# A change to a kernel

A Trainium2 kernel in Tile. Each change is traced through the code before it is run; then its result is given, and at the end why.

## The inputs

From the reference program:

~~~python
kernel_name = 'mk_xattn_ffn_d2_seqx_r4_82c9ed'
~~~

The reference program's inputs, by name, type and shape:

~~~text
x: float32 [16, 128, 512]
ctx_2048: float32 [16, 128, 512]
pos_BxS2: int32 [16, 128]
itok_BxS_4096_4607: int32 [16, 128]
L0_xattn_ln_w: float32 [512]
L0_xattn_ln_b: float32 [512]
L0_xattn_wq: float32 [2048, 512]
L0_xattn_wq_scale: float32 []
L0_xattn_q_in_scale: float32 [512]
L0_xattn_wqx: float32 [2048, 512]
L0_xattn_wqx_scale: float32 []
L0_xattn_qx_in_scale: float32 [512]
L0_xattn_wk: float32 [1024, 512]
L0_xattn_wk_scale: float32 []
L0_xattn_k_in_scale: float32 [512]
L0_xattn_wv: float32 [1024, 512]
L0_xattn_wv_scale: float32 []
L0_xattn_v_in_scale: float32 [512]
L0_xattn_w_kv_x: float32 [2048, 512]
L0_xattn_qln_w: float32 [128]
L0_xattn_qln_b: float32 [128]
L0_xattn_kln_w: float32 [128]
L0_xattn_kln_b: float32 [128]
L0_xattn_qxln_w: float32 [128]
L0_xattn_qxln_b: float32 [128]
L0_xattn_kxln_w: float32 [128]
L0_xattn_kxln_b: float32 [128]
L0_xattn_wproj: float32 [512, 4096]
L0_xattn_proj_w_scale: float32 []
L0_xattn_proj_in_scale: float32 []
L0_xattn_proj_smooth: float32 [4096]
L0_ffn_Wg: float32 [512, 8]
L0_ffn_w1: float32 [8, 512, 2048]
L0_ffn_w2: float32 [8, 2048, 512]
L1_xattn_Wq: float32 [2048, 512]
L1_xattn_Wk: float32 [512, 512]
L1_xattn_Wv: float32 [512, 512]
L1_xattn_Wo: float32 [512, 2048]
L1_xattn_q_norm_w: float32 [128]
L1_xattn_k_norm_w: float32 [128]
L1_ffn_router_w: float32 [8, 512]
L1_ffn_w1: float32 [8, 704, 512]
L1_ffn_w2: float32 [8, 512, 352]
~~~

## The kernel

This version passes the check below. Parts that the changes do not touch are left out, as marked.

~~~python
# ... lines 1 to 4 stand in the diff
from concourse import mybir
from concourse.ap import dram_disjoint_views
from concourse.masks import make_identity
from concourse._compat import with_exitstack
F32 = mybir.dt.float32
BF16 = mybir.dt.bfloat16
I32 = mybir.dt.int32
U32 = mybir.dt.uint32
U16 = mybir.dt.uint16
F32R = mybir.dt.float32r
AF = mybir.ActivationFunctionType
ALU = mybir.AluOpType
AX = mybir.AxisListType
PSUM = bass.MemoryType.PSUM
DRAM = bass.MemoryType.DRAM
P = 128
NB = 16
D = 512
NC = D // P
NH = 16
G0 = 8
G1 = 4
E = 8
SPAN = NB * P
CAP = 640
NBLK0 = CAP // P
SUMS = SPAN + CAP
FF0 = 2048
FF1 = 352
W_UNITS = 16
KEPT_UNITS = {"w1": 4, "w2": 6}
# ... lines 36 to 41 stand in the diff
SCALE = float(np.float32(1.0 / np.sqrt(128.0)))
TWO_PI = float(2.0 * np.pi)
TWO_PI_A = 6.28125
TWO_PI_B = float(np.float32(TWO_PI - TWO_PI_A))
TWO_PI_C = float(TWO_PI - TWO_PI_A - TWO_PI_B)
ROUND = 12582912.0
V_LNW, V_LNB, V_INS, V_SMOOTH, V_QLN, V_SCALARS, V_END = 0, 4, 8, 24, 56, 64, 70
QLN_W, QLN_B, KLN_W, KLN_B, QXLN_W, QXLN_B, KXLN_W, KXLN_B = range(V_QLN, V_QLN + 8)
S_WQ, S_WK, S_WV, S_WQX, S_PROJ_W, S_PROJ_IN = range(V_SCALARS, V_SCALARS + 6)
class InOrder:
    def __init__(self, tc, engine):
        self.tc, self.engine = tc, engine
    def __getattr__(self, name):
        call = getattr(self.engine, name)
        def emit(*args, **kwargs):
            return self.tc.keep_in_program_order(call(*args, **kwargs))
        return emit
class Engines:
    def __init__(self, tc, nc):
        self.tensor, self.vector = InOrder(tc, nc.tensor), InOrder(tc, nc.vector)
        self.scalar, self.gpsimd = InOrder(tc, nc.scalar), InOrder(tc, nc.gpsimd)
        self.sync = nc.sync
class Ops:
    def __init__(self, nc, tc, const):
        self.nc, self.tc, self.uid = nc, tc, 0
        self.ident = self.t(const, [P, P], F32, "ident")
        make_identity(nc, self.ident)
        self.ones = self.t(const, [P, P], F32, "ones")
        nc.gpsimd.memset(self.ones, 1.0)
        self.ones_b = self.t(const, [P, P], BF16, "ones_b")
        nc.gpsimd.memset(self.ones_b, 1.0)
        self.before_b = self.t(const, [P, P], BF16, "before_b")
        nc.gpsimd.affine_select(
            out=self.before_b, in_=self.ones_b, pattern=[[1, P]], compare_op=ALU.is_gt,
            fill=0.0, base=0, channel_multiplier=-1,
        )
        self.iota = self.t(const, [P, P], F32, "iota")
        nc.gpsimd.iota(
            self.iota, pattern=[[1, P]], base=0, channel_multiplier=0,
            allow_small_or_imprecise_dtypes=True,
        )
        self.tok = self.t(const, [P, NB], F32, "tok")
        nc.gpsimd.iota(
            self.tok, pattern=[[P, NB]], base=0, channel_multiplier=1,
            allow_small_or_imprecise_dtypes=True,
        )
        self.tok1 = self.t(const, [P, NB], F32, "tok1")
        nc.gpsimd.iota(
            self.tok1, pattern=[[P, NB]], base=1, channel_multiplier=1,
            allow_small_or_imprecise_dtypes=True,
        )
        self.mhalf = self.t(const, [P, 16], F32, "mhalf")
        nc.gpsimd.memset(self.mhalf, -0.5)
    def t(self, pool, shape, dt, tag, bufs=None):
        self.uid += 1
        return pool.tile(shape, dt, name=f"{tag}_{self.uid}", tag=tag, bufs=bufs)
    def rsqrt(self, out, in_):
        self.nc.gpsimd.tensor_tensor(out, in_, self.mhalf[:, : in_.shape[1]], ALU.pow)
    def ln_stats(self, pool, in_, eps):
        nc = self.nc
        st = self.t(pool, [P, 6], F32, "ln_st", 2)
        mv = self.t(pool, [P, 2], F32, "ln_mv", 2)
        nc.vector.bn_stats(st, in_)
        nc.vector.bn_aggr(mv, st)
        rs = self.t(pool, [P, 1], F32, "ln_rs", 2)
        nc.vector.tensor_scalar(rs, mv[:, 1:2], eps, None, ALU.add)
        return mv, rs
    def layernorm(self, pool, out, in_, eps):
        mv, rs = self.ln_stats(pool, in_, eps)
        self.rsqrt(rs, rs)
        self.nc.vector.tensor_scalar(out, in_, mv[:, 0:1], rs, ALU.subtract, ALU.mult)
    def transpose4(self, psum, in_, n=4):
        ps = self.t(psum, [P, n, P], F32, "tr")
        for c in range(n):
            self.nc.tensor.transpose(ps[:, c, :], in_[:, c * P : (c + 1) * P], self.ident)
        return ps
class Router:
    def __init__(self, ops, pool, x_dram, w, probs, hi_first, rows, turned):
        nc = ops.nc
        self.ops, self.pool, self.x_dram = ops, pool, x_dram
# ... lines 122 to 133 left out
        nc.vector.tensor_scalar(self.base, ops.iota[:, :E], float(SPAN), None, ALU.mult)
class Routing:
    def __init__(self, router, j, x, work, psum):
        self.r, self.j, self.x, self.work, self.psum = router, j, x, work, psum
    def tile(self, shape, dt, tag, bufs):
        return self.r.ops.t(self.work, shape, dt, tag, bufs)
# ... lines 140 to 150 left out
    def turn(self):
        self.ps = self.r.ops.transpose4(self.psum, self.xn)
    def turned(self):
        self.xT = self.tile([P, NC, P], F32, *self.r.turned)
        self.r.ops.nc.scalar.copy(self.xT, self.ps)
    def logits(self):
        r = self.r
        self.pl = r.ops.t(self.psum, [P, D], F32, "mm")
        for c in range(NC):
            r.ops.nc.tensor.matmul(
                self.pl[:, :E], self.xT[:, c, :], r.w[:, c, :], start=(c == 0), stop=(c == NC - 1)
# ... lines 162 to 183 left out
    def choice(self):
# ... lines 185 to 201 left out
        for k in range(2):
            nc.vector.tensor_scalar(
                oh[:, k, :], r.ops.iota[:, :E], ex[:, k : k + 1], None, ALU.is_equal
# ... lines 205 to 213 left out
    def ranks(self):
        ops = self.r.ops
        self.pp = ops.t(self.psum, [P, D], F32, "mm")
        ops.nc.tensor.matmul(self.pp[:, :E], ops.before_b, self.mask, start=True, stop=False)
        ops.nc.tensor.matmul(self.pp[:, :E], ops.ones_b, self.r.macc, start=False, stop=True)
    def slots(self):
# ... lines 220 to 234 left out
        si = self.tile([P, 3, 2], I32, "r_si", 2)
# ... lines 236 to 240 left out
    def parts(self):
        first, second = (1, 0) if self.r.hi_first else (0, 1)
        if not hasattr(self, "one"):
            self.one = self.tile([P, 2, P], F32R, "r_one", 1)
            self.two = self.tile([P, 2, 3 * P], F32R, "r_two", 1)
        return [[self.lohi[:, i, k : k + 1] for i in (first, second)] for k in range(2)]
    def onehots(self):
        r, nc, iota = self.r, self.r.ops.nc, self.r.ops.iota
        for k, (a, b) in enumerate(self.parts()):
            nc.vector.tensor_scalar(self.one[:, k, :], iota, a, None, ALU.is_equal)
            nc.vector.tensor_scalar(
                self.two[:, k, :P], iota, b, r.ops.tok1[:, self.j : self.j + 1], ALU.is_equal,
                ALU.mult,
            )
    def weighted(self):
        nc = self.r.ops.nc
        engine = nc.vector if self.j >= NB - 2 else nc.gpsimd
        for k, (_, b) in enumerate(self.parts()):
            for i in range(2):
                engine.tensor_scalar(
                    self.two[:, k, (i + 1) * P : (i + 2) * P], self.r.ops.iota, b,
                    self.halves[:, i, k : k + 1], ALU.is_equal, ALU.mult,
                )
    def entry(self):
        r = self.r
        self.pt = r.ops.t(self.psum, [P, D], F32, "mm")
        for k in range(2):
            r.ops.nc.tensor.matmul(
                self.pt[:, : 3 * P], self.one[:, k, :], self.two[:, k, :],
# ... lines 270 to 276 left out
def project(ops, psum, xT, w, cols):
    ps = ops.t(psum, [P, D], F32, "mm")
    for c in range(NC):
        ops.nc.tensor.matmul(
            ps, xT[:, c, :], w[:, c, cols], start=(c == 0), stop=(c == NC - 1)
        )
    return ps
# ... lines 284 to 287 left out
BANKS0 = {"mm": 3, "tr": 2, "sc": 1, "pv": 1, "po": 1}
# ... lines 289 to 291 left out
ORDER = (
# ... lines 293 to 318 left out
def heads(a):
    return a.rearrange("p (h d) -> p h d", d=P)
class Layer0:
    def __init__(self, ops, tc, args, x_dram, vec, router, small, wpool, work, dram, banks, kept_pool, ahead):
        self.plain, self.tc = ops.nc, tc
        self.kept_pool, self.ahead = kept_pool, ahead
        ops.nc = Engines(tc, ops.nc)
        nc, t = ops.nc, ops.t
        self.ops, self.args, self.x_dram, self.vec, self.router = ops, args, x_dram, vec, router
        self.wpool, self.work, self.banks = wpool, work, banks
# ... lines 329 to 332 left out
        self.rin = t(small, [P, 16], F32, "rin")
        nc.vector.reciprocal(self.rin, vec[:, V_INS : V_INS + 16])
        self.rsm = t(small, [P, 32], F32, "rsm")
        nc.vector.reciprocal(self.rsm, vec[:, V_SMOOTH : V_SMOOTH + 32])
        self.ws2 = t(small, [P, 4], F32, "ws2")
# ... lines 338 to 340 left out
        self.pscale = t(small, [P, 1], F32, "pscale")
# ... lines 342 to 345 left out
        self.lw = t(small, [P, 8], F32, "lw")
        for i, (col, scale, by) in enumerate((
# ... lines 348 to 350 left out
        )):
            s = 1.0 if scale is None else vec[:, scale : scale + 1]
            nc.vector.tensor_scalar(
                self.lw[:, i : i + 1], vec[:, col : col + 1], s, by, ALU.mult, ALU.mult
# ... lines 355 to 367 left out
    def place(self, quarter, what, dt):
        tag = self.places(what)
        self.units[tag] -= 1
        bufs = KEPT_UNITS.get(tag, W_UNITS)
        return self.ops.t(self.wpool if tag == "w" else self.kept_pool, [P, 2, D], dt, tag, bufs)
    def places(self, what):
        return {"k": "w1", "q0": "w2"}.get(what, "w")
    def pieces_of(self, quarter, what):
        n = NC if self.is_pair(quarter, what) else NC // 2
# ... lines 377 to 392 left out
    def mean(self, w):
        nc = self.ops.nc
        m = self.ops.t(self.wpool, [P, 4], F32, "mean", 8)
        nc.vector.tensor_reduce(m, heads(w), AX.X, ALU.add)
        nc.vector.tensor_scalar(m, m, 1.0 / P, None, ALU.mult)
        return m
    def centre(self, engine, w, m):
        engine.tensor_tensor(
            heads(w), heads(w), m.unsqueeze(2).to_broadcast([P, 4, P]), ALU.subtract
        )
    def prepare(self, quarter, what, i, centre=None):
        ops, nc, t = self.ops, self.ops.nc, self.ops.t
# ... lines 405 to 445 left out
        if ins is not None:
# ... lines 447 to 456 left out
    def find_low(self, quarter, what, i, raw, low):
        ops, nc, t, key = self.ops, self.ops.nc, self.ops.t, (quarter, what)
        made = {}
        def add():
            if key not in self.low:
                self.low[key] = t(self.wpool, [P, NC], F32, "low", 4)
# ... lines 463 to 466 left out
        def total():
            made["ps"] = t(self.banks, [P, D], F32, "mm")
            nc.tensor.matmul(made["ps"][:, :NC], ops.ones, self.low[key], start=True, stop=True)
        def say():
            made["sum"] = t(self.wpool, [P, 1], F32, "low_sum", 4)
            nc.vector.tensor_reduce(made["sum"], made["ps"][:, :NC], AX.X, ALU.add)
            made["any"] = t(self.wpool, [P, 1], I32, "low_any", 4)
            nc.vector.tensor_scalar(made["any"], made["sum"], 0.0, None, ALU.not_equal)
        def register():
            loads, values = self.plain.values_load_multi_w_load_instructions(
                made["any"][0:1, :], engines=(mybir.EngineType.PE,), min_val=0, max_val=1,
                skip_runtime_bounds_check_because="it is the result of a comparison",
            )
            for load in loads:
                self.tc.keep_in_program_order(load)
            self.any_low[key] = values[0]
        def added():
            add()
            self.adds[key] = self.adds.get(key, 0) + 1
            if self.adds[key] == NC:
# ... lines 487 to 502 left out
    def piece_step(self, name, n):
        step, slot = name[1], (name[2], n)
        if step == "l":
            first = self.raws and self.raws[0][0] == 0
            if self.raws and (name[2] == "a" or first or name[2] == "b" and n < 2 * NB):
# ... lines 508 to 517 left out
    def refill(self):
        seen = set()
        for piece in self.pieces:
# ... lines 521 to 523 left out
            plain = what == "v" and not pair
            if tag not in seen and self.units[tag] and (plain or piece in self.made):
# ... lines 526 to 533 left out
        if plain:
# ... lines 535 to 558 left out
    def project(self, n, xT, what):
        quarter = n // NB
        ops, nc = self.ops, self.ops.nc
        ps = ops.t(self.banks, [P, D], F32, "mm")
        pair = self.is_pair(quarter, what)
        ws = [(u, i) for u in self.weight(quarter, what) for i in range(2)]
        for at, (u, i) in enumerate(ws):
            c = at // 2 if pair else at
            nc.tensor.matmul(
                ps, xT[:, c, :], u[:, i, :], start=(at == 0), stop=(at == len(ws) - 1)
            )
        self.used(n, what)
        return ps
    def squares(self, ps):
# ... lines 573 to 575 left out
        for h in range(4):
            nc.scalar.activation(
                sq, ps[:, h * P : (h + 1) * P], AF.Square, accum_out=ss[:, h : h + 1]
# ... lines 579 to 585 left out
    def head_scale(self, ps, rs, tag):
        out = self.ops.t(self.work, [P, D], F32, tag, 1 if tag == "kn" else 2)
        self.ops.nc.vector.tensor_tensor(
            heads(out), heads(ps), rs.unsqueeze(2).to_broadcast([P, 4, P]), ALU.mult
        )
        return out
    def affine(self, pt, col, tag, bufs):
        out = self.ops.t(self.work, [P, 4, P], F32, tag, bufs)
        self.ops.nc.scalar.activation(
            out, pt, AF.Identity, bias=self.lw[:, col + 1 : col + 2],
            scale=self.lw[:, col : col + 1],
# ... lines 597 to 608 left out
    def load(self, n):
        ops, nc, t, work, s = self.ops, self.ops.nc, self.ops.t, self.work, self.at[n]
# ... lines 611 to 614 left out
        if QUARTERS[quarter][0] == 1:
            s["xk"] = t(work, [P, NC, P], F32, "xk", 2)
            nc.sync.dma_start(out=s["xk"], in_=self.args["ctxT"][b])
        else:
            s["xk"] = t(work, [P, NC, P], F32R, "xk", 2)
            self.fetch("k", b, s["xk"])
        if quarter in (1, 2):
            s["lnT"] = t(work, [P, NC, P], F32, "lnT", 2)
            nc.sync.dma_start(out=flat(s["lnT"]), in_=self.kept["lnT"][b])
        if quarter in (1, 3):
            s["xq"] = t(work, [P, NC, P], F32R, "xq", 3)
            self.fetch("q" if quarter == 3 else "qx", b, s["xq"])
    def load_v(self, n):
        ops, t, s = self.ops, self.ops.t, self.at[n]
        quarter, b = divmod(n, NB)
        if QUARTERS[quarter][0] == 1:
            s["xv"] = t(self.work, [P, NC, P], F32, "xv", 2)
            ops.nc.sync.dma_start(out=s["xv"], in_=self.args["ctxT"][b])
        else:
            s["xv"] = t(self.work, [P, NC, P], F32R, "xv", 2)
# ... lines 635 to 639 left out
        self.ops.nc.sync.dma_start(out=x, in_=old)
    def fetch(self, kind, b, out):
        self.ops.nc.sync.dma_start(out=flat(out).bitcast(F32), in_=self.kept[kind][b])
    def step(self, name, n):
        ops, nc, t, work = self.ops, self.ops.nc, self.ops.t, self.work
# ... lines 645 to 651 left out
        if name in STEP_NAMES:
            if quarter == 3:
                if name == "rn1":
                    s["job"] = Routing(self.router, b, s["xr"], work, self.banks)
# ... lines 656 to 679 left out
        elif name == "trK":
            s["k_tr"] = ops.transpose4(self.banks, s["kn"])
# ... lines 682 to 693 left out
        elif name == "xr":
            x = s["xr"]
            nc.vector.scalar_tensor_tensor(x, s["po"], self.pscale, x, ALU.mult, ALU.add)
            nc.sync.dma_start(out=self.x_dram[b], in_=x)
    def norm_step(self, name, b, s):
        ops, nc, t, vec, x = self.ops, self.ops.nc, self.ops.t, self.vec, s["x"]
# ... lines 700 to 706 left out
        elif name == "trX":
            s["x_tr"] = ops.transpose4(self.banks, x)
        else:
            lnT = s["lnT"] = t(self.work, [P, NC, P], F32, "lnT", 2)
            for c in range(NC):
                nc.scalar.activation(
                    lnT[:, c, :], s["x_tr"][:, c, :], AF.Identity,
# ... lines 714 to 717 left out
    def made_step(self, what, kind, b, s):
        ops, nc, t, work = self.ops, self.ops.nc, self.ops.t, self.work
        if what == "mul":
            y = s["y", kind] = t(work, [P, NC, P], BF16, "q_y", 2)
            i = 4 * KINDS.index(kind)
            nc.gpsimd.tensor_tensor(
                y, s["lnT"], self.rin[:, i : i + 4].unsqueeze(2).to_broadcast([P, NC, P]), ALU.mult
# ... lines 725 to 732 left out
        else:
            own = kind in ("q", "qx")
            out = t(work, [P, NC, P], F32R, "xq" if own else "z", 3 if own else 1)
# ... lines 736 to 739 left out
    def chunk_step(self, name, c, n, s):
        ops, nc, t, work = self.ops, self.ops.nc, self.ops.t, self.work
# ... lines 742 to 752 left out
        elif name == "trQ":
            s["q_tr", c] = ops.transpose4(self.banks, s["qn", c])
        elif name == "qT":
            s["qT", c] = self.affine(s["q_tr", c], 0 if half == 0 else 4, "qT", 1)
        elif name == "sc":
            sc = s["sc", c] = t(self.banks, [P, 4, P], F32, "sc")
# ... lines 759 to 779 left out
        elif name == "trP":
            s["p_tr", c] = ops.transpose4(self.banks, flat(s["p", c]))
# ... lines 782 to 784 left out
        elif name == "pv":
            pv = s["pv", c] = t(self.banks, [P, 4, P], F32, "pv")
# ... lines 787 to 791 left out
        elif name == "cy":
            y = s["cy", c] = t(work, [P, 4, P], BF16, "c_y", 2)
            h0 = first_head(quarter) + 4 * c
            for h in range(4):
                nc.scalar.activation(
                    y[:, h, :], s["pv", c][:, h, :], AF.Copy, scale=self.rsm[:, h0 + h : h0 + h + 1]
# ... lines 798 to 807 left out
        elif name == "po":
            if c == 0:
                s["po"] = t(self.banks, [P, D], F32, "po")
            ws = self.weight(quarter, f"p{c}")
            def add(h, i):
                nc.tensor.matmul(
                    s["po"], s["cq", c][:, h, :], ws[h][:, i, :],
# ... lines 815 to 817 left out
            with self.tc.If(self.any_low[quarter, f"p{c}"]):
# ... lines 819 to 853 left out
    def run(self):
        lags = dict(ORDER)
        last = max(lag for name, lag in ORDER if name[0] != "W")
        left = {}
        self.start()
        for period in range(4 * NB + lags["xr"]):
# ... lines 860 to 868 left out
            for at, (name, lag) in enumerate(ORDER):
# ... lines 870 to 887 left out
            for n in range(period - last + 1):
# ... lines 889 to 893 left out
        self.ops.nc = self.plain
def layer0_attention(ops, tc, args, x_dram, vec, router, kept_pool, ahead):
    with ExitStack() as ctx:
        small = ctx.enter_context(tc.tile_pool(name="a_small", bufs=1))
        wpool = ctx.enter_context(tc.tile_pool(name="a_w", bufs=1))
        work = ctx.enter_context(tc.tile_pool(name="a_work", bufs=1))
        dram = ctx.enter_context(tc.tile_pool(name="a_dram", bufs=1, space=DRAM))
        psum = ctx.enter_context(tc.tile_pool(name="a_ps", bufs=1, space=PSUM))
        class Banks:
            def tile(self, shape, dt, name, tag, bufs=None):
                return psum.tile(shape, dt, name=name, tag=tag, bufs=BANKS0[tag])
        Layer0(
            ops, tc, args, x_dram, vec, router, small, wpool, work, dram, Banks(), kept_pool, ahead
# ... lines 907 to 917 left out
def slot_rows(ops, pool, tokens, n, of=0, tag="e"):
# ... lines 919 to 921 left out
    source = t(pool, [P, n], I32, f"{tag}_source")
# ... lines 923 to 926 left out
    nc.vector.tensor_scalar(empty, ids, 0.0, behind, ALU.is_lt, ALU.mult)
    if of:
        part = t(pool, [P, n // of, of], F32, "e_part")
        nc.vector.tensor_scalar(
            part, ops.iota[:, :of].unsqueeze(1).to_broadcast([P, n // of, of]),
            float(NBLK0 - 1), float(P), ALU.min, ALU.mult,
        )
        there = t(pool, [P, n], F32, "e_there")
        nc.vector.tensor_scalar(there, ids, 0.0, None, ALU.is_lt)
        nc.vector.tensor_tensor(part, part, there.rearrange("p (e b) -> p e b", b=of), ALU.mult)
        nc.vector.tensor_tensor(empty, empty, part.rearrange("p e b -> p (e b)"), ALU.add)
    target = t(pool, [P, n], I32, f"{tag}_target")
# ... lines 939 to 950 left out
def rope_tables(ops, args, pool, nw, rope_dram):
    nc, t = ops.nc, ops.t
    H = P // 2
    posi = t(pool, [P, 2, NB], I32, "posi")
# ... lines 955 to 962 left out
    def batch(b):
# ... lines 964 to 978 left out
        for k, (i, w) in enumerate(((0, kw), (1, kw), (1, qw))):
# ... lines 980 to 988 left out
def weights0(ops, args, pool, e, f):
    w1 = ops.t(pool, [P, NC, 256], F32, "w1", KEPT_UNITS["w1"])
    ops.nc.sync.dma_start(out=w1, in_=args["f0_w1"][e, f])
    w2 = ops.t(pool, [P, 2, D], F32, "w2", KEPT_UNITS["w2"])
    ops.nc.sync.dma_start(out=w2, in_=args["f0_w2"][e, f])
    return w1, w2
class Experts0:
    SLICES = FF0 // P
    GROUP = 4
    FULL = NBLK0 - 1
    def __init__(
        self, ops, tc, args, router, x_dram, sum_dram, small, work, psum, kept_pool, zero, begun
    ):
        self.plain, self.tc = ops.nc, tc
        ops.nc = Engines(tc, ops.nc)
        self.ops, self.args, self.work, self.psum = ops, args, work, psum
# ... lines 1005 to 1007 left out
        self.source, self.target = slot_rows(ops, small, self.table[:, :P], P, SPAN // P)
        self.views = dram_disjoint_views(sum_dram, NBLK0)
        self.mark = sum_dram[SUMS - 1 :, :]
        self.xT, self.g, self.h, self.rest, self.outs = {}, {}, {}, {}, {}
        self.w = begun
        self.h_last = ops.t(psum, [P, self.GROUP, P], F32, "hl")
        self.o_last = ops.t(psum, [P, D], F32, "ol")
        ops.nc.vector.memset(self.h_last, 0.0)
        ops.nc.vector.memset(self.o_last, 0.0)
        used = ops.t(small, [P, E], I32, "used")
        last = self.table[:, :P].rearrange("p (e b) -> p e b", e=E)[:, :, self.FULL]
        ops.nc.vector.tensor_scalar(used, last, 0.0, None, ALU.is_gt)
        loads, self.used = self.plain.values_load_multi_w_load_instructions(
            used[0:1, :], engines=(mybir.EngineType.PE,), min_val=0, max_val=1,
            skip_runtime_bounds_check_because="it is the result of a comparison",
        )
        for i in loads:
            tc.keep_in_program_order(i)
    def column(self, e, b):
        return e * (SPAN // P) + b
    def fetch(self, e, b):
        g = self.g[e, b] = self.ops.t(self.work, [P, D], F32, "g", 3)
        col = self.column(e, b)
        gather(self.ops, g, self.x_dram, self.source[:, col : col + 1])
    def turn(self, e, b):
        if b == 0:
            self.xT[e] = self.ops.t(self.work, [P, NC, CAP], F32, "xT", 2)
        ps = self.ops.transpose4(self.psum, self.g.pop((e, b)))
        self.ops.nc.vector.tensor_copy(self.xT[e][:, :, b * P : (b + 1) * P], ps)
    def inner(self, ps, e, k, s):
        w1, at = self.w[e, k // 2][0], k % 2 * P
        for c in range(NC):
            self.ops.nc.tensor.matmul(
                ps, w1[:, c, at : at + P], self.xT[e][:, c, s],
                start=(c == 0), stop=(c == NC - 1),
# ... lines 1043 to 1048 left out
    def first(self, e, k):
# ... lines 1050 to 1052 left out
        ps = self.ops.t(self.psum, [P, n], F32, "h")
        self.inner(ps, e, k, slice(0, n))
        hT = self.h[e, k] = self.ops.t(self.work, [P, n], F32, "hT", 4)
        self.ops.nc.scalar.activation(hT, ps, AF.Relu)
    def second(self, e, *slices):
        if slices[0] == 0:
            self.outs[e] = [self.ops.t(self.psum, [P, D], F32, f"o{b}") for b in range(self.FULL)]
        for b, out in enumerate(self.outs[e]):
# ... lines 1061 to 1064 left out
    def last(self, e, group, before):
        g = self.GROUP
        with self.tc.If(self.used[e]):
            if before is not None:
                for i in range(g):
                    self.outer(self.o_last, e, before * g + i, self.rest[e, before][:, i, :])
            if group is not None:
# ... lines 1072 to 1074 left out
        if group is not None:
# ... lines 1076 to 1082 left out
    def result(self, e, b, out):
        nc = self.ops.nc
        y = self.ops.t(self.work, [P, D], F32, "y", 5)
        col = self.column(e, b)
        weight = self.table[:, P + col : P + col + 1]
# ... lines 1088 to 1091 left out
        scatter_add(self.ops, self.views[b], self.target[:, col : col + 1], y)
    def run(self, extra):
# ... lines 1094 to 1098 left out
        for i, (e, k) in enumerate(steps):
            self.first(e, k)
# ... lines 1101 to 1103 left out
            if at == self.GROUP - 1:
                self.last(e, group, group - 1 if group else None)
            if e and k == 0:
                self.last(e - 1, None, groups - 1)
# ... lines 1108 to 1116 left out
        self.last(E - 1, None, groups - 1)
        self.ops.nc = self.plain
def layer0_experts(ops, tc, args, router, x_dram, sum_dram, small, kept_pool, zero, begun, extra):
    with ExitStack() as ctx:
        work = ctx.enter_context(tc.tile_pool(name="b_work", bufs=1))
        psum = ctx.enter_context(tc.tile_pool(name="b_ps", bufs=1, space=PSUM))
        job = Experts0(
            ops, tc, args, router, x_dram, sum_dram, small, work, psum, kept_pool, zero, begun
# ... lines 1125 to 1148 left out
class Layer1:
# ... lines 1150 to 1155 left out
    def __init__(self, ops, args, x_rows, w, rope_dram, router, out, first, work, banks):
        self.ops, self.args, self.x_rows, self.rope_dram = ops, args, x_rows, rope_dram
        self.first = first
        self.wq, self.wk, self.wv, self.wo = w
        self.router, self.out, self.work, self.banks = router, out, work, banks
        self.at = [{} for _ in range(NB)]
    def load_first(self, b):
        t, nc, s = self.ops.t, self.ops.nc, self.at[b]
        s["cT"] = t(self.first, [P, NC, P], F32, "cT", 2)
        nc.sync.dma_start(out=s["cT"], in_=self.args["ctxT"][b])
        s["rp"] = t(self.first, [P, 3, 2, P], F32, "rp", 3)
        nc.sync.dma_start(out=s["rp"].rearrange("p i s h -> p (i s h)"), in_=self.rope_dram[b])
    def load_x(self, b, tag, bufs):
        s = self.at[b]
        pool = self.first if tag == "xn" else self.work
        s[tag] = self.ops.t(pool, [P, D], F32, tag, bufs)
        self.ops.nc.sync.dma_start(out=s[tag], in_=self.x_rows[b])
    def step(self, name, b):
        s = self.at[b]
        if name in STEP_NAMES:
            if name == "rn1":
                s["job"] = Routing(self.router, b, s["xr"], self.work, self.banks)
# ... lines 1178 to 1186 left out
    def token_step(self, name, b, s):
        ops, nc, t = self.ops, self.ops.nc, self.ops.t
# ... lines 1189 to 1198 left out
        elif name == "trX":
            s["x_tr"] = ops.transpose4(self.banks, s["xn"])
        elif name == "hT":
            s["hT"] = t(self.work, [P, NC, P], F32, "hT", 2)
            nc.scalar.copy(s["hT"], s["x_tr"])
        else:
            nc.vector.tensor_tensor(s["xr"], s["xr"], s["po"], ALU.add)
            nc.sync.dma_start(out=self.out[b * P : (b + 1) * P, :], in_=s["xr"])
    def rotation(self, name, s, key, i):
        ops, nc, t, work = self.ops, self.ops.nc, self.ops.t, self.work
        H = P // 2
        if name == "sq":
            sq = t(work, [P, P], F32, "rms_sq", 2)
            ss = s["ss", key] = t(work, [P, 4], F32, "rms_ss", 4)
            for h in range(4):
                nc.scalar.activation(
                    sq, s["ps", key][:, h * P : (h + 1) * P], AF.Square,
# ... lines 1216 to 1221 left out
        elif name == "n":
            n = s["n", key] = t(work, [P, 4, P], F32, "qn", 2)
            nc.vector.tensor_tensor(
                n, heads(s["ps", key]), s["rs", key].unsqueeze(2).to_broadcast([P, 4, P]), ALU.mult
# ... lines 1226 to 1242 left out
        elif name == "tr":
            s["tr", key] = ops.transpose4(self.banks, flat(s["a", key]))
    def key_step(self, name, r, b, s):
        ops, nc, t = self.ops, self.ops.nc, self.ops.t
        src = s["hT"] if r and name in ("Kp", "Vp") else s["cT"]
        if name == "Kp":
            s["ps", "k", r] = project(ops, self.banks, src, self.wk, slice(0, D))
        elif name == "Vp":
            s["vp", r] = project(ops, self.banks, src, self.wv, slice(0, D))
# ... lines 1252 to 1255 left out
        elif name == "KT":
            if "kT" not in s:
                s["kT"] = t(self.work, [P, G1, 2 * P], F32, "kT", 3)
            nc.scalar.copy(s["kT"][:, :, r * P : (r + 1) * P], s["tr", ("k", r)])
        else:
            if name == "Ksq":
                s["ps", ("k", r)] = s["ps", "k", r]
            self.rotation(name[1:], s, ("k", r), r)
    def query_step(self, name, c, s):
        ops = self.ops
        if name == "p":
            s["ps", c] = project(ops, self.banks, s["hT"], self.wq, slice(c * D, (c + 1) * D))
        elif name == "T":
            s["qT", c] = ops.t(self.work, [P, 4, P], F32, "qT", 2)
            ops.nc.scalar.copy(s["qT", c], s["tr", c])
        else:
            self.rotation(name, s, c, 2)
    def chunk_step(self, name, c, b, s):
        ops, nc, t, work = self.ops, self.ops.nc, self.ops.t, self.work
        what, i = name[:2], int(name[2]) if len(name) > 2 else 0
        if what == "sc":
            sc = s["sc", c, i] = t(self.banks, [P, 2, 2 * P], F32, "sc")
# ... lines 1278 to 1289 left out
            for h in range(2):
                nc.scalar.activation(
                    s["p", c][:, 2 * i + h, :], s["sc", c, i][:, h, :], AF.Exp,
                    bias=s["nm", c, i][:, h : h + 1], scale=1.0,
                    accum_out=s["sm", c][:, 2 * i + h : 2 * i + h + 1],
                )
        elif what == "pn":
            rs = t(work, [P, 4], F32, "sm_rs", 2)
            nc.vector.reciprocal(rs, s["sm", c])
            for h in range(4):
                p = s["p", c][:, h, :]
                nc.vector.tensor_scalar(p, p, rs[:, h : h + 1], None, ALU.mult)
        elif what == "Pt":
            pp = s["pp", c, i] = t(self.banks, [P, 4, P], F32, "tr")
            for h in range(4):
                nc.tensor.transpose(
                    pp[:, h, :], s["p", c][:, h, i * P : (i + 1) * P], ops.ident
                )
        elif what == "PT":
            if ("pT", c) not in s:
                s["pT", c] = t(work, [P, 2, 4, P], F32, "pT", 2)
            copy = nc.vector.tensor_copy if i else nc.scalar.copy
            copy(s["pT", c][:, i], s["pp", c, i])
        elif what == "pv":
            pv = s["pv", c] = t(self.banks, [P, 4, P], F32, "pv")
            for r in range(2):
                nc.tensor.matmul(
                    pv, s["v"][:, r, c * P : (c + 1) * P], s["pT", c][:, r],
                    start=(r == 0), stop=(r == 1),
                )
        elif what == "oT":
            s["oT", c] = t(work, [P, 4, P], F32, "oT", 2)
            nc.scalar.copy(s["oT", c], s["pv", c])
        else:
            if c == 0:
                s["po"] = t(self.banks, [P, D], F32, "po")
            for h in range(4):
                nc.tensor.matmul(
                    s["po"], s["oT", c][:, h, :], self.wo[:, 4 * c + h, :],
                    start=(c == 0 and h == 0), stop=(c == 3 and h == 3),
                )
    def run(self):
        lags = dict(ORDER1)
        last = max(lags.values())
        for b in range(2):
            self.load_first(b)
        for name, b in self.AHEAD:
            self.step(name, b)
        for period in range(NB + last):
            for b, call in (
                (period - lags["Kp0"] + 1, self.load_first),
                (period - lags["xr"] + 1, lambda b: self.load_x(b, "xr", 3)),
            ):
                if 0 <= b < NB and (call != self.load_first or b >= 2):
                    call(b)
            for name, lag in ORDER1:
                if 0 <= period - lag < NB and (name, period - lag) not in self.AHEAD:
                    self.step(name, period - lag)
            if period >= last:
                self.at[period - last].clear()
def layer1_attention(ops, tc, args, x_rows, w, rope_dram, router, out, first):
    with ExitStack() as ctx:
        work = ctx.enter_context(tc.tile_pool(name="c_work", bufs=1))
        psum2 = ctx.enter_context(tc.tile_pool(name="c_ps", bufs=2, space=PSUM))
        psum1 = ctx.enter_context(tc.tile_pool(name="c_ps1", bufs=1, space=PSUM))
        class Banks:
            def tile(self, shape, dt, name, tag, bufs=None):
                pool = psum1 if tag in ("pv", "po") else psum2
                return pool.tile(shape, dt, name=name, tag=tag)
        scheduled, ops.nc = ops.nc, Engines(tc, ops.nc)
        Layer1(ops, args, x_rows, w, rope_dram, router, out, first, work, Banks()).run()
        ops.nc = scheduled
class Blocks1:
    def __init__(self, ops, tc, args, router, x_dram, out, small, work, psum):
        self.ops, self.tc, self.args, self.router = ops, tc, args, router
        self.x_dram, self.out, self.work, self.psum = x_dram, out, work, psum
        nc, t = ops.nc, ops.t
# ... lines 1367 to 1372 stand in the diff
        nc.sync.dma_start(out=self.w[:, e, :FW1], in_=self.args["f1_w1"][rows, :])
        nc.sync.dma_start(out=self.w[:, e, FW1:], in_=self.args["f1_w2"][rows, :])
    def load_rest(self, s):
        self.ops.nc.vector.tensor_copy(self.w[:, 1, 0:1], s["g"][:, 0:1])
        for e in range(1, E):
# ... lines 1378 to 1384 stand in the diff
                start=True, stop=True,
            )
        source, target = slot_rows(self.ops, small, ps[:, :n], n, tag=tag)
        weight = self.ops.t(small, [P, n], F32, f"{tag}_weight")
        nc.vector.tensor_copy(weight, ps[:, P : P + n])
        return source, target, weight
    def tables(self, small):
        ops, nc, t, router = self.ops, self.ops.nc, self.ops.t, self.router
        iota = ops.iota
# ... lines 1394 to 1400 stand in the diff
        step = t(small, [P, n], F32, "step")
        nc.vector.tensor_scalar(step, iota[:, :n], float(P), None, ALU.mult)
        cmp = t(small, [P, E, n], F32, "cmp")
        nc.vector.tensor_tensor(
            cmp, count.unsqueeze(2).to_broadcast([P, E, n]),
            step.unsqueeze(1).to_broadcast([P, E, n]), ALU.is_gt,
        )
        blocks = t(small, [P, E], F32, "blocks")
        nc.vector.tensor_reduce(blocks, cmp, AX.X, ALU.add)
        end = t(small, [P, E], F32, "end")
        nc.vector.tensor_copy(end[:, 0:1], blocks[:, 0:1])
        for e in range(1, E):
# ... lines 1413 to 1418 stand in the diff
        cmpj = t(small, bj, F32, "cmpj")
        nc.vector.tensor_tensor(
            cmpj, iota[:, :NBLK1].unsqueeze(2).to_broadcast(bj),
            end.unsqueeze(1).to_broadcast(bj), ALU.is_ge,
        )
        eb = t(small, [P, NBLK1], F32, "eb")
        nc.vector.tensor_reduce(eb, cmpj, AX.X, ALU.add)
        nc.vector.tensor_scalar(eb, eb, float(E - 1), None, ALU.min)
        self.col = t(small, [P, NBLK1], I32, "e_col")
        nc.vector.tensor_scalar(self.col, eb, float(FW), None, ALU.mult)
        nc.vector.tensor_tensor(
            cmpj, iota[:, :E].unsqueeze(1).to_broadcast(bj),
            eb.unsqueeze(2).to_broadcast(bj), ALU.is_equal,
        )
        nc.vector.tensor_tensor(cmpj, cmpj, first.unsqueeze(1).to_broadcast(bj), ALU.mult)
        place = t(small, [P, NBLK1], F32, "place")
        nc.vector.tensor_reduce(place, cmpj, AX.X, ALU.add)
        nc.vector.tensor_tensor(place, iota[:, :NBLK1], place, ALU.subtract)
        nc.vector.scalar_tensor_tensor(place, eb, float(n), place, ALU.mult, ALU.add)
        pick = t(small, [P, NBLK1], F32, "pick")
        nc.vector.tensor_scalar(pick, place, ops.tok[:, 0:1], None, ALU.is_equal)
        self.blocks = self.slots(small, pick, NBLK1, "e")
    def column(self, i, j):
        return self.blocks[i][:, j : j + 1] if j else self.block0[i]
    def gather(self, j, s):
# ... lines 1444 to 1474 stand in the diff
    def product(self, j, s):
        self.ops.nc.vector.scalar_tensor_tensor(
# ... lines 1477 to 1499 stand in the diff
    def add(self, j, s):
        scatter_add(self.ops, self.out, self.column(1, j), s["y"])
    def run(self):
        self.plain, self.ops.nc = self.ops.nc, Engines(self.tc, self.ops.nc)
        order = (
            (self.gather, 0), (self.register, 2), (self.first, 3, 0), (self.turn_act, 4),
            (self.turned_act, 4), (self.gate, 3), (self.first, 3, 1), (self.product, 3),
            (self.turn, 2), (self.turned, 2), (self.second, 4), (self.result, 4), (self.add, 4),
        )
        for period in range(NBLK1 + 4):
            for step, lag, *more in order:
                j = period - lag
                if 0 <= j < NBLK1:
                    step(j, self.at[j], *more)
                    if j == 0 and step == self.turned:
                        self.load_rest(self.at[2])
        self.ops.nc = self.plain
def layer1_experts(ops, tc, args, router, x_dram, out):
# ... lines 1518 to 1524 stand in the diff
    nc = tc.nc
    const = ctx.enter_context(tc.tile_pool(name="const", bufs=1))
    dram = ctx.enter_context(tc.tile_pool(name="dram", bufs=1, space=DRAM))
    ops = Ops(nc, tc, const)
    t = ops.t
    vec = t(const, [P, V_END], F32, "vec")
    nc.sync.dma_start(out=vec, in_=args["vec"])
    wr = t(const, [P, 2, NC, E], F32, "wr")
    nc.sync.dma_start(out=wr[:, 0], in_=args["wg"])
    nc.sync.dma_start(out=wr[:, 1], in_=args["router"])
    nw = t(const, [P, 2 * P], F32, "nw")
    nc.sync.dma_start(out=nw, in_=args["norms"])
    x0_dram = t(dram, [SPAN, D], F32, "x0_dram")
    x1_dram = t(dram, [SPAN, D], F32, "x1_dram")
    x_dram = t(dram, [SUMS, D], F32, "x_dram")
    x_rows = [x_dram[b * P : (b + 1) * P, :] for b in range(NB)]
    rope_dram = [t(dram, [P, 6 * P], F32, f"rope{b}") for b in range(NB)]
    rpool0 = ctx.enter_context(tc.tile_pool(name="r0", bufs=1))
    rpool1 = ctx.enter_context(tc.tile_pool(name="r1", bufs=1))
    router0 = Router(ops, rpool0, x0_dram, wr[:, 0], True, False, ("xn", 2), ("lnT", 2))
    router1 = Router(ops, rpool1, x1_dram, wr[:, 1], False, True, ("r_xn", 1), ("r_xT", 1))
    kept = ExitStack()
    kept_pool = kept.enter_context(tc.tile_pool(name="kept", bufs=1, side="right"))
    begun = {}
    zero = []
    def begin_experts():
        for f in range(AHEAD0):
            begun[0, f] = weights0(ops, args, kept_pool, 0, f)
    ahead = {
        2 * NB: lambda: zero.append(rows_behind(ops, kept_pool, x_dram, out)),
        4 * NB + 2: begin_experts,
    }
    layer0_attention(ops, tc, args, x_rows, vec, router0, kept_pool, ahead)
    with tc.tile_pool(name="c_w", bufs=1) as wpool:
        wq = t(wpool, [P, NC, NH * P], F32, "c_wq")
        wk = t(wpool, [P, NC, D], F32, "c_wk")
        wv = t(wpool, [P, NC, D], F32, "c_wv")
        wo = t(wpool, [P, NH, D], F32, "c_wo")
        def ahead(work):
            loads = [(wk, args["Wk"]), (wv, args["Wv"])]
            for c in range(4):
                s = slice(c * D, (c + 1) * D)
                loads.append((wq[:, :, s], args["Wq"][:, :, s]))
            for c in range(4):
                h = slice(4 * c, 4 * c + 4)
                loads.append((wo[:, h, :], args["Wo"][:, h, :]))
            calls = rope_tables(ops, args, work, nw, rope_dram)
            def load(to, source):
                ops.nc.vector.memset(to[:, 0:1, 0:1], 0.0)
                nc.sync.dma_start(out=to, in_=source)
            return calls + [lambda a=a: load(*a) for a in loads]
        layer0_experts(
            ops, tc, args, router0, x0_dram, x_dram, wpool, kept_pool, zero[0], begun, ahead
        )
        kept.close()
        layer1_attention(
            ops, tc, args, x_rows, (wq, wk, wv, wo), rope_dram, router1, out, wpool
        )
    layer1_experts(ops, tc, args, router1, x1_dram, out)
def _layouts(i):
    f = np.ascontiguousarray
    def rows(w):
        return f(w.T.reshape(w.shape[1] // P, P, w.shape[0]).transpose(1, 0, 2))
    def cols(v):
        return v.reshape(-1, P).T
    vec = [cols(i["L0_xattn_ln_w"]), cols(i["L0_xattn_ln_b"])]
    vec += [cols(i[f"L0_xattn_{n}_in_scale"]) for n in ("q", "k", "v", "qx")]
    vec.append(cols(i["L0_xattn_proj_smooth"]))
    vec += [
        cols(i[f"L0_xattn_{n}_{s}"]) for n in ("qln", "kln", "qxln", "kxln") for s in ("w", "b")
    ]
    for n in ("wq_scale", "wk_scale", "wv_scale", "wqx_scale", "proj_w_scale", "proj_in_scale"):
        vec.append(np.broadcast_to(i[f"L0_xattn_{n}"].reshape(1, 1), (P, 1)))
    norms = np.concatenate([i["L1_xattn_q_norm_w"], i["L1_xattn_k_norm_w"]])
    pos = np.stack([i["pos_BxS2"].T, i["itok_BxS_4096_4607"].T], axis=1)
    steps = np.arange(0, P, 2, dtype=np.float32) / np.float32(P)
    inv_freq = np.float32(1.0) / np.power(np.float32(10000.0), steps)
    w2 = i["L1_ffn_w2"].transpose(0, 2, 1)
    w2 = np.concatenate([w2, np.zeros((E, 3 * P - FF1, D), w2.dtype)], axis=1)
    return {
        "x": f(i["x"].reshape(SPAN, D)),
        "ctxT": f(i["ctx_2048"].reshape(NB, P, NC, P).transpose(0, 3, 2, 1)),
# ... lines 1607 to 1617 left out
        "f0_w1": f(i["L0_ffn_w1"].reshape(E, NC, P, 8, 256).transpose(0, 3, 2, 1, 4)),
# ... lines 1619 to 1624 left out
        "f1_w1": f(
            i["L1_ffn_w1"].transpose(0, 2, 1).reshape(E, NC, P, 2 * FF1)
            .transpose(0, 2, 1, 3).reshape(E * P, NC * 2 * FF1)
# ... lines 1628 to 1630 left out
def kernel(**inputs):
    import concourse.bacc as bacc
    from concourse.bass_utils import run_bass_kernel_spmd
# ... lines 1634 to 1644 left out
~~~

## The check

Each version is built for the chip and then run in the instruction-level simulator with its race detector on. The run must end, and the outputs must be finite and agree with the reference within bounds. A version can fail by a data race, a semaphore race, a deadlock, NaN or inf, wrong values, a read of memory that it has not written, or a refusal by the build. The simulator fills memory that was never written with NaN and refuses most reads of bytes that still belong to an earlier tile. Tile gives a tile its slot at its first write; tiles of one tag take their slots in the order in which the code first writes them, while other ready work may be reordered; a deadlock over slots is found when the kernel is built. The race detector takes semaphore waits and drains, with what follows from them, as order. Queue order serves between TensorE's matmuls and transposes, except in the row-tile case below; on another engine it does not order a compute instruction's write after an earlier compute instruction's read, whatever the distance. It also counts as data races, when nothing orders them, two engines on one PSUM bank and 32-partition quadrant, reads included; two matmuls from different row tiles of one tiling mode into one bank and quadrant; and two Pool instructions in which different Q7 cores both read or both write the same 16 partitions, the cores being counted from each operand's start partition. A wait on an engine's compute instruction covers its earlier compute instructions. Most reads of SBUF or PSUM bytes last written under another tensor's name are refused, padding included.

## Change 1, to the kernel above

~~~diff
--- before.py
+++ after.py
@@ -1,4 +1,4 @@
-from contextlib import ExitStack
+from contextlib import ExitStack, nullcontext
 import numpy as np
 import concourse.bass as bass
 import concourse.tile as tile
@@ -36,6 +36,7 @@
 AHEAD0 = 3
 RAW_BUFS = 4
 NBLK1 = (2 * SPAN + E * (P - 1)) // P
+BRANCH1 = 34
 FW1 = NC * 2 * FF1
 FW = FW1 + 3 * D
 FP8_MAX = 448.0
@@ -1367,6 +1368,10 @@
         self.w = t(small, [P, E, FW], F32, "e_w")
         self.load(0)
         self.at = [{} for _ in range(NBLK1)]
+        self.banks = {
+            name: [t(psum, [P, D], F32, f"{name}{i}") for i in range(n)]
+            for name, n in (("x_tr", 1), ("a_tr", 1), ("h0", 2), ("h1", 2), ("po", 2))
+        }
         self.tables(small)
     def load(self, e):
         nc, rows = self.ops.nc, slice(e * P, (e + 1) * P)
@@ -1378,7 +1383,7 @@
             self.load(e)
     def slots(self, small, which, n, tag):
         nc, table = self.ops.nc, self.router.table
-        ps = self.ops.t(self.psum, [P, D], F32, "po")
+        ps = self.banks["po"][0]
         for i in range(2):
             nc.tensor.matmul(
                 ps[:, i * P : i * P + n], table[:, i * P : (i + 1) * P], which,
@@ -1394,7 +1399,7 @@
         n = SPAN // P
         self.block0 = self.slots(small, ops.ident[:, 0:1], 1, "e0")
         self.gather(0, self.at[0])
-        pc = t(self.psum, [P, D], F32, "po")
+        pc = self.banks["po"][1]
         nc.tensor.matmul(pc[:, :E], ops.ones_b, router.macc, start=True, stop=True)
         count = t(small, [P, E], F32, "count")
         nc.vector.tensor_scalar(count, pc[:, :E], 1.0, None, ALU.max)
@@ -1413,6 +1418,10 @@
             nc.vector.tensor_tensor(
                 end[:, e : e + 1], end[:, e - 1 : e], blocks[:, e : e + 1], ALU.add
             )
+        self.needed = t(small, [P, NBLK1], I32, "needed")
+        nc.vector.tensor_scalar(
+            self.needed, iota[:, :NBLK1], end[:, E - 1 : E], None, ALU.is_lt
+        )
         first = t(small, [P, E], F32, "first")
         nc.vector.tensor_tensor(first, end, blocks, ALU.subtract)
         bj = [P, NBLK1, E]
@@ -1444,31 +1453,42 @@
         if "g" not in s:
             s["g"] = self.ops.t(self.work, [P, D], F32, "g", 4)
             gather(self.ops, s["g"], self.x_dram, self.column(0, j))
+    def value(self, tile, j, last):
+        loads, values = self.plain.values_load_multi_w_load_instructions(
+            tile[0:1, j : j + 1], engines=(mybir.EngineType.PE,), min_val=0, max_val=last,
+            skip_runtime_bounds_check_because="block j is of one of the first j + 1 experts",
+        )
+        for i in loads:
+            self.tc.keep_in_program_order(i)
+        return values[0]
+    def there(self, s):
+        return self.tc.If(s["needed"]) if "needed" in s else nullcontext()
     def register(self, j, s):
         last = min(j, E - 1)
-        loads, values = self.plain.values_load_multi_w_load_instructions(
-            self.col[0:1, j : j + 1], engines=(mybir.EngineType.PE,), min_val=0,
-            max_val=last * FW,
-            skip_runtime_bounds_check_because="block j is of one of the first j + 1 experts",
-        )
-        for i in loads:
-            self.tc.keep_in_program_order(i)
-        s["col"] = values[0]
+        if j >= BRANCH1:
+            s["needed"] = self.value(self.needed, j, 1)
+        s["col"] = self.value(self.col, j, last * FW)
         s["w"] = self.w[:, : last + 1, :].rearrange("p e f -> p (e f)")
     def columns(self, s, k, at, n):
         return s["w"][:k, bass.ds(s["col"] + at, n)]
     def turn(self, j, s):
-        s["x_tr"] = self.ops.transpose4(self.psum, s["g"])
+        s["x_tr"] = heads(self.banks["x_tr"][0])
+        with self.there(s):
+            for c in range(NC):
+                self.ops.nc.tensor.transpose(
+                    s["x_tr"][:, c, :], s["g"][:, c * P : (c + 1) * P], self.ops.ident
+                )
     def turned(self, j, s):
         s["xT"] = self.ops.t(self.work, [P, NC, P], F32, "xT", 2)
         self.ops.nc.vector.tensor_copy(s["xT"], s["x_tr"])
     def first(self, j, s, k):
-        ps = s["h", k] = self.ops.t(self.psum, [P, FF1], F32, f"h{k}")
-        for c in range(NC):
-            self.ops.nc.tensor.matmul(
-                ps, s["xT"][:, c, :], self.columns(s, P, (2 * c + k) * FF1, FF1),
-                start=(c == 0), stop=(c == NC - 1),
-            )
+        ps = s["h", k] = self.banks[f"h{k}"][j % 2][:, :FF1]
+        with self.there(s):
+            for c in range(NC):
+                self.ops.nc.tensor.matmul(
+                    ps, s["xT"][:, c, :], self.columns(s, P, (2 * c + k) * FF1, FF1),
+                    start=(c == 0), stop=(c == NC - 1),
+                )
     def gate(self, j, s):
         s["act"] = self.ops.t(self.work, [P, FF1], F32, "act", 2)
         self.ops.nc.scalar.activation(s["act"], s["h", 0], AF.Silu)
@@ -1477,23 +1497,25 @@
             s["act"], s["act"], self.column(2, j), s["h", 1], ALU.mult, ALU.mult
         )
     def turn_act(self, j, s):
-        py = s["a_tr"] = self.ops.t(self.psum, [P, 4, P], F32, "tr")
-        for c, n in enumerate((P, P, FF1 - 2 * P)):
-            self.ops.nc.tensor.transpose(
-                py[:n, c, :], s["act"][:, c * P : c * P + n], self.ops.ident
-            )
+        py = s["a_tr"] = heads(self.banks["a_tr"][0])
+        with self.there(s):
+            for c, n in enumerate((P, P, FF1 - 2 * P)):
+                self.ops.nc.tensor.transpose(
+                    py[:n, c, :], s["act"][:, c * P : c * P + n], self.ops.ident
+                )
     def turned_act(self, j, s):
         nc, rest = self.ops.nc, FF1 - 2 * P
         s["aT"] = self.ops.t(self.work, [P, 3, P], F32, "aT", 2)
         nc.scalar.copy(s["aT"][:, 0:2, :], s["a_tr"][:, 0:2, :])
         nc.vector.tensor_copy(s["aT"][:rest, 2, :], s["a_tr"][:rest, 2, :])
     def second(self, j, s):
-        s["po"] = self.ops.t(self.psum, [P, D], F32, "po")
-        for c, n in enumerate((P, P, FF1 - 2 * P)):
-            self.ops.nc.tensor.matmul(
-                s["po"], s["aT"][:n, c, :], self.columns(s, n, FW1 + c * D, D),
-                start=(c == 0), stop=(c == 2),
-            )
+        s["po"] = self.banks["po"][j % 2]
+        with self.there(s):
+            for c, n in enumerate((P, P, FF1 - 2 * P)):
+                self.ops.nc.tensor.matmul(
+                    s["po"], s["aT"][:n, c, :], self.columns(s, n, FW1 + c * D, D),
+                    start=(c == 0), stop=(c == 2),
+                )
     def result(self, j, s):
         s["y"] = self.ops.t(self.work, [P, D], F32, "y", 3)
         self.ops.nc.scalar.copy(s["y"], s["po"])
@@ -1518,7 +1540,7 @@
     with ExitStack() as ctx:
         small = ctx.enter_context(tc.tile_pool(name="d_small", bufs=1))
         work = ctx.enter_context(tc.tile_pool(name="d_work", bufs=1))
-        psum = ctx.enter_context(tc.tile_pool(name="d_ps", bufs=2, space=PSUM))
+        psum = ctx.enter_context(tc.tile_pool(name="d_ps", bufs=1, space=PSUM))
         Blocks1(ops, tc, args, router, x_dram, out, small, work, psum).run()
 @with_exitstack
 def xattn_moe_two_layers(ctx: ExitStack, tc: tile.TileContext, args, out):
~~~

### Trace

1. The hunks in order.
- Import of `nullcontext`; constant `BRANCH1 = 34`.
- `__init__`: eight persistent PSUM tiles `[P, D]` F32: `x_tr0`, `a_tr0`, `h00`, `h01`, `h10`, `h11`, `po0`, `po1`.
- `slots`: `ps` becomes `banks["po"][0]`. `tables`: `pc` becomes `banks["po"][1]`.
- `needed`, `[P, NBLK1]` I32, from `iota < end[:, 7]`.
- `value`, `there`, `register`: a second PE register load for j >= 34.
- `turn`, `first`, `turn_act`, `second`: PE work goes to fixed banks, under `tc.If(s["needed"])` for j >= 34.
- Pool `d_ps`: `bufs` 2 to 1.

2. PSUM space. Each tile is 512 × 4 = 2048 bytes per partition, one bank. Tags are `f"{name}{i}"`, eight distinct names, one slot each: 16 KiB. The Trainium skill, "PSUM — Partial Sum Buffer", gives 8 banks of 2 KiB, so the fit is exact. `transpose4` and `t(psum, …)` no longer occur in the printed `Blocks1` lines, so no ninth tag appears. The pools of `layer1_attention` have closed. No tag is shared, so no slot wait can form a cycle.

3. Counts. NBLK1 = (4096 + 8 × 127) // 128 = 5112 // 128 = 39. Blocks 34 to 38 are conditional: 5 blocks × 5 steps = 25 `If` blocks. `iota[:, :39]` lies within 128 columns.

4. `needed`. The form, `tensor_scalar` with an fp32 pointer scalar, a comparison and an I32 output, is a VectorE SBUF operation with both operands from partition 0. `end[:, 7:8]` is written by the e = 7 trip just above. `end[7]` is the sum over experts of ceil(max(count, 1)/128). With 4096 assignments it lies between 32 and 39, typically near 36. A block j < end[7] has `needed` = 1 and runs. For j >= end[7], `eb` sums to 8 and is clamped to 7, and `place` = 112 + j − first[7], a position past expert 7's filled blocks. Skipping therefore touches only blocks with no token. Values 0 and 1 fit `max_val=1`.

5. Register before use. `register` has lag 2 and precedes `turn` (lag 2) in `order`, so `s["needed"]` exists when `turn` calls `there`. The other steps have lags 3 and 4. In period p, `register(p-2)` is emitted before `second(p-4)`, so three blocks hold registers: `col` and `needed` each, six values instead of three. The Trainium skill does not say how many registers PE has; `Experts0` holds eight `used` values at once.

6. `po` in `tables`. The first `slots` writes `po0[:, 0:1]` and `po0[:, 128:129]`, each with `start=True`. The second start clears the bank's bits but not column 0's data, and nothing accumulates. `slot_rows` and the `weight` copy read those columns on VectorE. The second `slots` rewrites `po0[:, 0:39]` and `[:, 128:167]` on the same tile, so Tile's write-after-read tracking places it behind those reads. The results `source`, `target` and `weight` are SBUF tiles with tags `e0_*` and `e_*`; `block0` holds no PSUM view. `pc` in `po1` is read by `count` before `second(1)`, in program order on one tile.

7. Single bank `x_tr0`. Period p emits `turn(p-2)` and then `turned(p-2)` at once. Period 2: block 0 writes all four chunks, and the copy reads them. Period 3: block 1 overwrites after that copy in program order. Period 40: block 38, the last. The write of block j+1 never falls between the write and read of block j.

8. Single bank `a_tr0`. `turn_act(p-4)` is followed at once by `turned_act(p-4)`. Written: `[:128, 0]`, `[:128, 1]`, `[:96, 2]`, as 352 − 256 = 96. Read: `[:, 0:2, :]` on ScalarE and `[:96, 2, :]` on VectorE, exactly those regions. The two readers share a bank and quadrants, which the same skill page counts as a collision when concurrent. Both are accesses of one tile, and Tile serialises same-bank pairs of two engines within a tensor.

9. `h` banks. Period p: `first(p-3, 0)`, then `gate(p-3)` on ScalarE, `first(p-3, 1)`, `product(p-3)` on VectorE. Block 0 uses `h00` and `h10`, block 1 `h01` and `h11`, block 2 `h00` again in period 5, after `gate(0)` in period 3. Each group writes columns 0 to 351 with `start=(c == 0)` and `stop=(c == 3)` inside one `If`, so a skip never leaves half a group. Each bank has one group open at a time.

10. `po` in the loop. `second(j)` writes all 512 columns of `po[j % 2]` with `start=(c == 0)`, and `result(j)` follows in the same period. The third matmul has 96 contraction rows starting at partition 0, the same row tile position as the others, unchanged by the diff.

11. Reads after a skipped write: is unwritten or foreign PSUM read? Suppose end[7] = 36, so blocks 36, 37 and 38 are skipped. `turned(36)` reads `x_tr0`, last written by `turn(35)` under the same name. `gate(36)` reads `h00[:, :352]` from block 34, `product` reads `h10`, and `result(37)` reads `po1` from block 35. In the worst case, end[7] <= 34, the unconditional blocks 32 and 33 have filled both parities of `h0`, `h1` and `po`, and block 33 has filled `x_tr0` and `a_tr0`. Persistent tiles close this suspicion: every read region holds finite data of the same tensor.

12. Do stale values reach `out`? In a skipped block `product` multiplies by the weight column, but `second` is skipped, so `y` copies the nonzero `po` of an earlier block, and `scatter_add(… self.column(1, j), s["y"])` is unconditional. All slots of that block are empty. `slot_rows` forms `empty` from `ids < 0` times `behind`, and `rows_behind(ops, kept_pool, x_dram, out)` is called in the kernel, which points to empty slots being sent to spare rows. The lines forming `target`, `scatter_add` and the final slice of `out` are left out. The printed `is_lt`/`behind` line moves empty slots off their plain index, and `Experts0.result` already scatters a stale `o_last` by the same route. Each added value is finite, and at most five such adds occur.

13. Can `place` of a skipped block leave the table? If expert 7 has b7 blocks, j − first[7] ≤ 38 − end[7] + b7, about 4 + 3 = 7 < 16, so `pick` still matches one partition. This code is unchanged.

14. Order around the `If`. Only PE instructions are inside, and the condition is loaded for PE alone. Inputs `g`, `xT`, `act` and `aT` are written outside, unconditionally, and all slot allocations sit outside the branch, so a skip changes no slot hand-over. Tile schedules each `If` as one unit and generates the semaphores; the write-after-read edges on persistent banks (`turned(j-1)` before `turn(j)`) are ordinary tile dependencies. Neighbours on PE: the register loads are kept in program order ahead of the branches. No explicit wait was removed. `bass.ds(s["col"] + at, n)` inside a branch uses a register loaded before it, in PE order.

15. Weighing. No certain fault appears. The riskiest new access is `nc.scalar.copy(s["y"], s["po"])` with its scatter after a skipped `second`. Step 11 closes the read through the unconditional blocks 32 and 33 on persistent banks, and the `empty … behind` line directs the stale rows away from tokens. Lesser risks are a build refusal over register expressions inside `If`, and semaphore handling of skipped units. The forecast is a pass.

Verdict before the run: it passes the check (chance of passing: 77 in 100).

### Result

The version passed the check. It also gave the right result on a Trainium2 chip.

## Why change 1 passed

A near version read memory that it had not written, or went out of bounds:

~~~text
RuntimeError: Attempt to read data for psum tensor tr_7835_28842 (id: 2012) accessed memory that's potentially conflicting with
  - tr_7826_28795 (line 98, id: 2007)
~~~

From that version to this one:

~~~diff
--- before.py
+++ after.py
@@ -1369,4 +1369,8 @@
         self.load(0)
         self.at = [{} for _ in range(NBLK1)]
+        self.banks = {
+            name: [t(psum, [P, D], F32, f"{name}{i}") for i in range(n)]
+            for name, n in (("x_tr", 1), ("a_tr", 1), ("h0", 2), ("h1", 2), ("po", 2))
+        }
         self.tables(small)
     def load(self, e):
@@ -1380,5 +1384,5 @@
     def slots(self, small, which, n, tag):
         nc, table = self.ops.nc, self.router.table
-        ps = self.ops.t(self.psum, [P, D], F32, "po")
+        ps = self.banks["po"][0]
         for i in range(2):
             nc.tensor.matmul(
@@ -1396,5 +1400,5 @@
         self.block0 = self.slots(small, ops.ident[:, 0:1], 1, "e0")
         self.gather(0, self.at[0])
-        pc = t(self.psum, [P, D], F32, "po")
+        pc = self.banks["po"][1]
         nc.tensor.matmul(pc[:, :E], ops.ones_b, router.macc, start=True, stop=True)
         count = t(small, [P, E], F32, "count")
@@ -1469,5 +1473,5 @@
         return s["w"][:k, bass.ds(s["col"] + at, n)]
     def turn(self, j, s):
-        s["x_tr"] = self.ops.t(self.psum, [P, NC, P], F32, "tr")
+        s["x_tr"] = heads(self.banks["x_tr"][0])
         with self.there(s):
             for c in range(NC):
@@ -1479,5 +1483,5 @@
         self.ops.nc.vector.tensor_copy(s["xT"], s["x_tr"])
     def first(self, j, s, k):
-        ps = s["h", k] = self.ops.t(self.psum, [P, FF1], F32, f"h{k}")
+        ps = s["h", k] = self.banks[f"h{k}"][j % 2][:, :FF1]
         with self.there(s):
             for c in range(NC):
@@ -1494,5 +1498,5 @@
         )
     def turn_act(self, j, s):
-        py = s["a_tr"] = self.ops.t(self.psum, [P, 4, P], F32, "tr")
+        py = s["a_tr"] = heads(self.banks["a_tr"][0])
         with self.there(s):
             for c, n in enumerate((P, P, FF1 - 2 * P)):
@@ -1506,5 +1510,5 @@
         nc.vector.tensor_copy(s["aT"][:rest, 2, :], s["a_tr"][:rest, 2, :])
     def second(self, j, s):
-        s["po"] = self.ops.t(self.psum, [P, D], F32, "po")
+        s["po"] = self.banks["po"][j % 2]
         with self.there(s):
             for c, n in enumerate((P, P, FF1 - 2 * P)):
@@ -1537,5 +1541,5 @@
         small = ctx.enter_context(tc.tile_pool(name="d_small", bufs=1))
         work = ctx.enter_context(tc.tile_pool(name="d_work", bufs=1))
-        psum = ctx.enter_context(tc.tile_pool(name="d_ps", bufs=2, space=PSUM))
+        psum = ctx.enter_context(tc.tile_pool(name="d_ps", bufs=1, space=PSUM))
         Blocks1(ops, tc, args, router, x_dram, out, small, work, psum).run()
 @with_exitstack
~~~

The place most open to failure is a PSUM read after a skipped write. For blocks 34 to 38 the PE work sits under `with self.there(s):`, while the readers always run, among them `tensor_copy(s["xT"], s["x_tr"])` and the copies out of `s["a_tr"]`. The deciding rule comes from the check and the message: most reads of SBUF or PSUM bytes last written under another tensor's name are refused.

The near version made a fresh tile for each block, `self.ops.t(self.psum, [P, NC, P], F32, "tr")`. When the branch was not taken, that tile was never written and its slot still held an earlier tile. The message shows this: the read of `tr_7835_28842` met `tr_7826_28795`. Both `turn` and `turn_act` used tag `tr` there, and the message does not name the step. The reader is likely `turned`, since lag 2 reaches a skipped block before lag 4.

Here `self.banks` creates eight tiles once, 2048 bytes per partition each, which `bufs=1` fits into the eight banks. `heads(self.banks["x_tr"][0])` keeps one name, and blocks 0 to 33 write it unconditionally; the same holds for the regions of `a_tr` that `turned_act` reads. Blocks 32 and 33 fill both parities of `h0`, `h1` and `po`. A skipped block therefore reads finite data of its own tensor. Fresh `h` and `po` tiles would likely be refused in the same way (not run). The near version on a chip: not run.

The trace in hindsight. Step 11 decided it: "Persistent tiles close this suspicion" names the fault that the near version met. Step 2 is wrong in one clause: `t(psum, …)` still occurs once in `Blocks1`, in the line that makes the eight tiles of `self.banks`; its conclusion, no ninth tag, holds. 

Step 12 rested on left-out lines: the forming of `target`, the body of `scatter_add`, and the call that scatters `o_last`. Step 6 rested on the unprinted parts of `slot_rows`. "Typically near 36" in step 4 and "about 4 + 3 = 7" in step 13 were guesses at the routing.

For these inputs the result settles that stale rows do not spoil the output, that the build accepts six live PE values and register slices inside `If`, and that skipped units leave the semaphores sound. The near version's message shows that at least one block is skipped.

To carry over. When a change puts PE writes under `tc.If` and leaves their readers outside, check for each reader who wrote those bytes under that tile's name on the path where the branch is skipped. A tile made once and written by earlier unconditional trips covers the read; a fresh tile per trip that is written only under the branch does not.
